# A change to a kernel

A Trainium2 kernel in Tile for eight cores. Each change is traced through the code before it is run; then its result is given, and at the end why.

## The inputs

From the reference program:

~~~python
kernel_name = 'mk_cond_seq_d1_seqx_r4_b30a02'
~~~

The reference program's inputs, by name, type and shape, before any split over the cores:

~~~text
x: bfloat16 [2, 1024, 256]
cond_1024: bfloat16 [2, 256]
L0_cond_norm1_w: bfloat16 [256]
L0_cond_film1_w: bfloat16 [256, 512]
L0_cond_film1_b: bfloat16 [512]
L0_cond_q_w: bfloat16 [256, 256]
L0_cond_q_b: bfloat16 [256]
L0_cond_k_w: bfloat16 [256, 256]
L0_cond_k_b: bfloat16 [256]
L0_cond_v_w: bfloat16 [256, 256]
L0_cond_v_b: bfloat16 [256]
L0_cond_proj_w: bfloat16 [256, 256]
L0_cond_proj_b: bfloat16 [256]
L0_cond_norm2_w: bfloat16 [256]
L0_cond_film2_w: bfloat16 [256, 512]
L0_cond_film2_b: bfloat16 [512]
L0_cond_mlp_w1: bfloat16 [256, 1024]
L0_cond_mlp_b1: bfloat16 [1024]
L0_cond_mlp_w2: bfloat16 [1024, 256]
L0_cond_mlp_b2: bfloat16 [256]
~~~

## The kernel

This version passes the check below.

~~~python
from concourse import bass, mybir
from concourse.libnrt import (
    PhysicalAddress,
    get_dma_mask_from_physical,
    logical_to_physical_core_id,
)
from concourse.masks import make_identity
F32 = mybir.dt.float32
BF16 = mybir.dt.bfloat16
ACT = mybir.ActivationFunctionType
ALU = mybir.AluOpType
AX = mybir.AxisListType
PRE = "L0_cond_"
def input_shard_spec():
    return {"x": ("core_a", None, None), "cond_1024": ("core_a", None)}
def kernel(tc, ins, outs):
    nc = tc.nc
    out = outs[0]
    x = ins["x"]
    w = {k[len(PRE):]: v for k, v in ins.items() if k.startswith(PRE)}
    cond = ins["cond_1024"]
    with (
        tc.sbuf_pool(name="const", bufs=1) as cp,
        tc.sbuf_pool(name="work", bufs=2) as wp,
        tc.psum_pool(name="ps", bufs=4) as ps,
        tc.psum_pool(name="acc", bufs=2) as pacc,
    ):
        vec = cp.tile([26, 128], BF16, name="vec")
        own = cp.tile([128, 2, 256], BF16, name="own")
        xr = cp.tile([128, 8, 256], BF16, name="xr")
        wt = {}
        for name, cols in (("q_w", 256), ("k_w", 256), ("v_w", 256), ("proj_w", 256),
                           ("film1_w", 512), ("film2_w", 512), ("mlp_w1", 1024)):
            wt[name] = cp.tile([128, 2, cols], BF16, name=name)
        w2 = cp.tile([128, 8, 256], BF16, name="w2")
        brow = cp.tile([1, 2, 256], BF16, name="brow")
        def rows(ap, n):
            return ap[:].rearrange("(r c) -> r c", r=n)
        def wload(eng, name):
            eng.dma_start(out=wt[name][:], in_=w[name][:, :].rearrange("(k p) c -> p k c", p=128))
        pid = nc.sync.partition_id()
        nc.sync.dma_start(
            out=own[:],
            in_=x[0, bass.ds((pid % 4) * 256, 256), :].rearrange("(p t) d -> p t d", t=2),
        )
        nc.scalar.dma_start(out=vec[24:26, :], in_=cond[0, :].rearrange("(r c) -> r c", r=2))
        wload(nc.scalar, "film1_w")
        nc.gpsimd.dma_start(out=vec[0:2, :], in_=rows(w["norm1_w"], 2))
        nc.gpsimd.dma_start(out=vec[2:6, :], in_=rows(w["film1_b"], 4))
        nc.gpsimd.dma_start(out=vec[6:8, :], in_=rows(w["q_b"], 2))
        wload(nc.sync, "q_w")
        wload(nc.sync, "k_w")
        xv = x[0].rearrange("(p t) d -> p t d", t=8)
        nc.sync.dma_start(out=xr[:], in_=xv)
        nc.gpsimd.dma_start(out=vec[8:10, :], in_=rows(w["v_b"], 2))
        nc.gpsimd.dma_start(out=vec[10:12, :], in_=rows(w["norm2_w"], 2))
        nc.gpsimd.dma_start(out=vec[12:16, :], in_=rows(w["film2_b"], 4))
        nc.gpsimd.dma_start(out=vec[16:24, :], in_=rows(w["mlp_b1"], 8))
        wload(nc.sync, "v_w")
        wload(nc.sync, "proj_w")
        wload(nc.scalar, "film2_w")
        nc.gpsimd.dma_start(out=brow[:, 0, :], in_=w["proj_b"][:].unsqueeze(0))
        nc.gpsimd.dma_start(out=brow[:, 1, :], in_=w["mlp_b2"][:].unsqueeze(0))
        wload(nc.sync, "mlp_w1")
        nc.sync.dma_start(out=w2[:], in_=w["mlp_w2"][:, :].rearrange("(k p) c -> p k c", p=128))
        ident = cp.tile([128, 128], BF16, name="ident")
        make_identity(nc, ident[:])
        ones = cp.tile([1, 128], BF16, name="ones")
        nc.vector.memset(ones[:], 1.0)
        mhalf = cp.tile([128, 8], F32, name="mhalf")
        nc.vector.memset(mhalf[:], -0.5)
        def transpose(dst_ps, src):
            nc.tensor.transpose(dst_ps, src, ident[: src.shape[0], : src.shape[0]])
        def rstd(dst, ss):
            n = ss.shape[1]
            t = wp.tile([128, n], F32, name="rst")
            nc.vector.tensor_scalar(t[:], ss, 1.0 / 256, 1e-6, op0=ALU.mult, op1=ALU.add)
            nc.gpsimd.tensor_tensor(out=dst, in0=t[:], in1=mhalf[:, :n], op=ALU.pow)
        vps = ps.tile([128, 26], BF16, name="vps", tag="ps")
        transpose(vps[:], vec[:])
        vc = cp.tile([128, 26], F32, name="vc")
        nc.vector.tensor_copy(vc[:], vps[:])
        condc = cp.tile([128, 2], BF16, name="condc")
        nc.vector.tensor_copy(condc[:], vps[:, 24:26])
        def film(fw, b0, nw0, tag):
            fps = ps.tile([128, 4], F32, name="fps", tag="ps")
            for c in range(4):
                for k in range(2):
                    nc.tensor.matmul(fps[:, c:c + 1], lhsT=fw[:, k, c * 128:(c + 1) * 128],
                                     rhs=condc[:, k:k + 1], start=(k == 0), stop=(k == 1))
            ss = cp.tile([128, 4], F32, name="ss" + tag)
            nc.vector.tensor_tensor(out=ss[:], in0=fps[:], in1=vc[:, b0:b0 + 4], op=ALU.add)
            a = cp.tile([128, 2], F32, name="a" + tag)
            nc.vector.scalar_tensor_tensor(out=a[:], in0=ss[:, 0:2], scalar=1.0,
                                           in1=vc[:, nw0:nw0 + 2], op0=ALU.add, op1=ALU.mult)
            return a, ss[:, 2:4]
        a1, s1 = film(wt["film1_w"], 2, 0, "1")
        s1b = cp.tile([128, 2], BF16, name="s1b")
        nc.vector.tensor_copy(s1b[:], s1)
        a1s = cp.tile([128, 2], F32, name="a1s")
        nc.vector.tensor_scalar(a1s[:], a1[:], 1.0 / 16, None, op0=ALU.mult)
        a2, s2 = film(wt["film2_w"], 12, 10, "2")
        def wT(name):
            t = cp.tile([128, 2, 256], BF16, name=name + "T")
            for k in range(2):
                p = ps.tile([128, 256], BF16, name="wtp", tag="ps")
                for j in range(2):
                    transpose(p[:, j * 128:(j + 1) * 128], wt[name][:, j, k * 128:(k + 1) * 128])
                nc.vector.tensor_copy(t[:, k, :], p[:])
            return t
        wqT = wT("q_w")
        wkT = wT("k_w")
        wvT = wT("v_w")
        G = cp.tile([128, 2, 256], BF16, name="G")
        wvp = cp.tile([128, 2, 256], BF16, name="wvp")
        for dst, l, r in ((G, wqT, wkT), (wvp, wvT, wt["proj_w"])):
            for d in range(2):
                p = ps.tile([128, 256], F32, name="gps", tag="ps")
                for j in range(2):
                    nc.tensor.matmul(p[:], lhsT=l[:, j, d * 128:(d + 1) * 128], rhs=r[:, j, :],
                                     start=(j == 0), stop=(j == 1))
                nc.vector.tensor_scalar(dst[:, d, :], p[:], a1[:, d:d + 1], None, op0=ALU.mult)
        def col_mm(lhs, rhs, add, tag):
            p = ps.tile([128, 2], F32, name="cps", tag="ps")
            for m in range(2):
                for k in range(2):
                    nc.tensor.matmul(p[:, m:m + 1], lhsT=lhs[:, k, m * 128:(m + 1) * 128],
                                     rhs=rhs[:, k:k + 1], start=(k == 0), stop=(k == 1))
            c = cp.tile([128, 2], BF16, name=tag)
            nc.vector.tensor_tensor(out=c[:], in0=p[:], in1=add, op=ALU.add)
            return c
        cq = col_mm(wt["q_w"], s1b, vc[:, 6:8], "cq")
        cv = col_mm(wt["v_w"], s1b, vc[:, 8:10], "cv")
        gps = ps.tile([128, 2], F32, name="cps", tag="ps")
        for m in range(2):
            for k in range(2):
                nc.tensor.matmul(gps[:, m:m + 1], lhsT=wkT[:, k, m * 128:(m + 1) * 128],
                                 rhs=cq[:, k:k + 1], start=(k == 0), stop=(k == 1))
        gcol = cp.tile([128, 2], F32, name="gcol")
        nc.vector.tensor_tensor(out=gcol[:], in0=gps[:], in1=a1s[:], op=ALU.mult)
        def normed(dst, src, n, tag):
            ss = cp.tile([128, n], F32, name="ssq" + tag)
            junk = wp.tile([128, 256], BF16, name="junk")
            for t in range(n):
                nc.vector.tensor_tensor_reduce(out=junk[:], in0=src[:, t, :], in1=src[:, t, :],
                                               scale=1.0, scalar=0.0, op0=ALU.mult, op1=ALU.add,
                                               accum_out=ss[:, t:t + 1])
            r = cp.tile([128, n], F32, name="r" + tag)
            rstd(r[:], ss[:])
            for t in range(n):
                nc.vector.tensor_scalar(dst[:, t, :], src[:, t, :], r[:, t:t + 1], None, op0=ALU.mult)
        xo = cp.tile([128, 2, 256], BF16, name="xo")
        normed(xo, own, 2, "o")
        xoT = cp.tile([128, 2, 256], BF16, name="xoT")
        for d in range(2):
            p = ps.tile([128, 256], BF16, name="xop", tag="ps")
            for t in range(2):
                transpose(p[:, t * 128:(t + 1) * 128], xo[:, t, d * 128:(d + 1) * 128])
            nc.vector.tensor_copy(xoT[:, d, :], p[:])
        PT = cp.tile([128, 2, 256], BF16, name="PT")
        for e in range(2):
            p = ps.tile([128, 256], F32, name="ptp", tag="ps")
            for d in range(2):
                nc.tensor.matmul(p[:], lhsT=G[:, d, e * 128:(e + 1) * 128], rhs=xoT[:, d, :],
                                 start=(d == 0), stop=(d == 1))
            nc.vector.tensor_scalar(PT[:, e, :], p[:], a1s[:, e:e + 1], gcol[:, e:e + 1],
                                    op0=ALU.mult, op1=ALU.add)
        xn = cp.tile([128, 8, 256], BF16, name="xn")
        normed(xn, xr, 8, "k")
        xnT = cp.tile([128, 2, 1024], BF16, name="xnT")
        for t in range(8):
            p = ps.tile([128, 2, 128], BF16, name="xnp", tag="ps")
            for d in range(2):
                transpose(p[:, d, :], xn[:, t, d * 128:(d + 1) * 128])
            nc.scalar.copy(xnT[:, :, t * 128:(t + 1) * 128], p[:])
        cvb = cp.tile([128, 2, 128], BF16, name="cvb")
        nc.vector.tensor_copy(cvb[:], cv[:].unsqueeze(2).to_broadcast([128, 2, 128]))
        cyp = ps.tile([128, 256], F32, name="cyp", tag="ps")
        for k in range(2):
            nc.tensor.matmul(cyp[:], lhsT=cvb[:, k, :], rhs=wt["proj_w"][:, k, :], start=(k == 0), stop=False)
        nc.tensor.matmul(cyp[:], lhsT=ones[:], rhs=brow[:, 0, :], start=False, stop=True)
        xres = cp.tile([128, 2, 256], F32, name="xres")
        for t in range(2):
            nc.vector.tensor_tensor(out=xres[:, t, :], in0=cyp[:], in1=own[:, t, :], op=ALU.add)
        AT = cp.tile([128, 8, 256], BF16, name="AT")
        rL = cp.tile([128, 2], F32, name="rL")
        for t in range(2):
            sp = pacc.tile([128, 1024], F32, name="sp", tag="acc")
            for h in range(2):
                for e in range(2):
                    nc.tensor.matmul(sp[:, h * 512:(h + 1) * 512], lhsT=PT[:, e, t * 128:(t + 1) * 128],
                                     rhs=xnT[:, e, h * 512:(h + 1) * 512], start=(e == 0), stop=(e == 1))
            mx = wp.tile([128, 1], F32, name="mx")
            nc.vector.tensor_reduce(out=mx[:], in_=sp[:], axis=AX.X, op=ALU.max, negate=True)
            A = wp.tile([128, 8, 128], BF16, name="A")
            L = wp.tile([128, 1], F32, name="L")
            nc.scalar.activation(out=A[:], in_=sp[:].rearrange("p (a b) -> p a b", a=8), func=ACT.Exp, bias=mx[:], accum_out=L[:])
            nc.vector.reciprocal(rL[:, t:t + 1], L[:])
            for h in range(2):
                p = ps.tile([128, 4, 128], BF16, name="atp", tag="ps")
                for j in range(4):
                    transpose(p[:, j, :], A[:, h * 4 + j, :])
                nc.vector.tensor_copy(AT[:, h * 4:h * 4 + 4, t * 128:(t + 1) * 128], p[:])
        UT = cp.tile([128, 2, 256], BF16, name="UT")
        for e in range(2):
            p = ps.tile([128, 256], F32, name="utp", tag="ps")
            for m in range(8):
                nc.tensor.matmul(p[:], lhsT=xn[:, m, e * 128:(e + 1) * 128], rhs=AT[:, m, :],
                                 start=(m == 0), stop=(m == 7))
            nc.vector.tensor_copy(UT[:, e, :], p[:])
        x1 = cp.tile([128, 2, 256], F32, name="x1")
        h2T = cp.tile([128, 2, 256], BF16, name="h2T")
        for t in range(2):
            p = ps.tile([128, 256], F32, name="yp", tag="ps")
            for e in range(2):
                nc.tensor.matmul(p[:], lhsT=UT[:, e, t * 128:(t + 1) * 128], rhs=wvp[:, e, :],
                                 start=(e == 0), stop=(e == 1))
            nc.vector.scalar_tensor_tensor(out=x1[:, t, :], in0=p[:], scalar=rL[:, t:t + 1], in1=xres[:, t, :],
                                           op0=ALU.mult, op1=ALU.add)
            junk = wp.tile([128, 256], BF16, name="junk2")
            ss = wp.tile([128, 1], F32, name="ss2")
            nc.scalar.activation(out=junk[:], in_=x1[:, t, :], func=ACT.Square, accum_out=ss[:])
            r2 = wp.tile([128, 1], F32, name="r2")
            rstd(r2[:], ss[:])
            x2 = wp.tile([128, 256], BF16, name="x2")
            nc.vector.tensor_scalar(x2[:], x1[:, t, :], r2[:], None, op0=ALU.mult)
            p2 = ps.tile([128, 2, 128], BF16, name="x2p", tag="ps")
            for d in range(2):
                transpose(p2[:, d, :], x2[:, d * 128:(d + 1) * 128])
                nc.vector.tensor_scalar(h2T[:, d, t * 128:(t + 1) * 128], p2[:, d, :], a2[:, d:d + 1], s2[:, d:d + 1],
                                        op0=ALU.mult, op1=ALU.add)
        g = cp.tile([128, 8, 256], BF16, name="g")
        for j in range(8):
            p = ps.tile([128, 256], F32, name="m1p", tag="ps")
            for d in range(2):
                nc.tensor.matmul(p[:], lhsT=wt["mlp_w1"][:, d, j * 128:(j + 1) * 128], rhs=h2T[:, d, :],
                                 start=(d == 0), stop=(d == 1))
            nc.scalar.activation(out=g[:, j, :], in_=p[:], func=ACT.Gelu, bias=vc[:, 16 + j:17 + j])
        res = cp.tile([128, 2, 256], BF16, name="res")
        for t in range(2):
            p = pacc.tile([128, 256], F32, name="m2p", tag="acc")
            nc.tensor.matmul(p[:], lhsT=ones[:], rhs=brow[:, 1, :], start=True, stop=False)
            for j in range(8):
                nc.tensor.matmul(p[:], lhsT=g[:, j, t * 128:(t + 1) * 128], rhs=w2[:, j, :],
                                 start=False, stop=(j == 7))
            nc.vector.tensor_tensor(out=res[:, t, :], in0=p[:], in1=x1[:, t, :], op=ALU.add)
        every = cp.tile([128, 7, 2, 256], BF16, name="every")
        oflat = out[:, :, :].rearrange("b n d -> (b n) d").rearrange("(r p t) d -> p r t d", p=128, t=2)
        with tc.collective(replica_groups=[list(range(8))], shared_outs=[every[:]], sems=1) as cc:
            for arm in tc.SwitchCoreId([mybir.EngineType.Pool, mybir.EngineType.SP], n=128):
                rank = arm.logical % 8
                if rank == 0:
                    cc.wait_entry_barrier(synchronizes=[every[:]])
                    inc = 0
                    for r in range(1, 8):
                        src = logical_to_physical_core_id(arm.logical + r)
                        inc += get_dma_mask_from_physical(src, arm.pa.phys).bit_count()
                    nc.sync.dma_start(out=oflat[:, 0], in_=res[:])
                    cc.wait_inc(cc.sems[0], inc, acquire=[every[:]])
                    nc.sync.dma_start(out=oflat[:, 1:8], in_=every[:])
                else:
                    root = PhysicalAddress.from_phys(logical_to_physical_core_id(arm.logical - rank))
                    cc.remote_dma(every[:, rank - 1], res[:], remote_sem=cc.sems[0], pid=root.pnc,
                                  routing_id=root.rid,
                                  dma_engine_mask=get_dma_mask_from_physical(arm.pa.phys, root.phys))
~~~

## The check

Each version is built for the chip and then run in the instruction-level simulator with its race detector on. The run must end, and the outputs must be finite and agree with the reference within bounds. A version can fail by a data race, a semaphore race, a deadlock, NaN or inf, wrong values, a read of memory that it has not written, or a refusal by the build. The simulator fills memory that was never written with NaN and refuses most reads of bytes that still belong to an earlier tile. Tile gives a tile its slot at its first write; tiles of one tag take their slots in the order in which the code first writes them, while other ready work may be reordered; a deadlock over slots is found when the kernel is built.

## Change 1, to the kernel above

~~~diff
--- before.py
+++ after.py
@@ -10,6 +10,7 @@
 ACT = mybir.ActivationFunctionType
 ALU = mybir.AluOpType
 AX = mybir.AxisListType
+ENG = mybir.EngineType
 PRE = "L0_cond_"
 def input_shard_spec():
     return {"x": ("core_a", None, None), "cond_1024": ("core_a", None)}
@@ -21,11 +22,33 @@
     cond = ins["cond_1024"]
     with (
         tc.sbuf_pool(name="const", bufs=1) as cp,
-        tc.sbuf_pool(name="work", bufs=2) as wp,
-        tc.psum_pool(name="ps", bufs=4) as ps,
-        tc.psum_pool(name="acc", bufs=2) as pacc,
+        tc.sbuf_pool(name="junk", bufs=6) as jp,
+        tc.psum_pool(name="pss", bufs=3) as pss,
+        tc.psum_pool(name="psu", bufs=2) as psu,
+        tc.psum_pool(name="psm", bufs=3) as psm,
+        tc.manual_schedule(),
     ):
-        vec = cp.tile([26, 128], BF16, name="vec")
+        every = cp.tile([128, 2, 7, 256], BF16, name="every")
+        groups = [list(range(8))]
+        ident = cp.tile([128, 128], BF16, name="ident")
+        make_identity(nc, ident[:])
+        wz = cp.tile([128, 512], BF16, name="wz")
+        nc.vector.memset(wz[:], 0.0)
+        ones = cp.tile([1, 128], BF16, name="ones")
+        nc.vector.memset(ones[:], 1.0)
+        epsb = cp.tile([128, 1], F32, name="epsb")
+        nc.vector.memset(epsb[:], 1e-6)
+        lnw = cp.tile([128, 1], F32, name="lnw")
+        nc.scalar.activation(out=lnw[:], in_=epsb[:], func=ACT.Ln)
+        def warm(n, cols=512):
+            for _ in range(n):
+                p = psu.tile([128, 512], F32, name="wp", tag="u")
+                nc.tensor.matmul(p[:, :cols], lhsT=wz[:, :128], rhs=wz[:, :cols], start=True, stop=True)
+        condr = cp.tile([2, 128], BF16, name="condr")
+        vecA = cp.tile([8, 128], BF16, name="vecA")
+        vecB = cp.tile([8, 128], BF16, name="vecB")
+        b1r = cp.tile([4, 2, 128], BF16, name="b1r")
+        brow = cp.tile([1, 2, 256], BF16, name="brow")
         own = cp.tile([128, 2, 256], BF16, name="own")
         xr = cp.tile([128, 8, 256], BF16, name="xr")
         wt = {}
@@ -33,221 +56,282 @@
                            ("film1_w", 512), ("film2_w", 512), ("mlp_w1", 1024)):
             wt[name] = cp.tile([128, 2, cols], BF16, name=name)
         w2 = cp.tile([128, 8, 256], BF16, name="w2")
-        brow = cp.tile([1, 2, 256], BF16, name="brow")
         def rows(ap, n):
             return ap[:].rearrange("(r c) -> r c", r=n)
         def wload(eng, name):
             eng.dma_start(out=wt[name][:], in_=w[name][:, :].rearrange("(k p) c -> p k c", p=128))
-        pid = nc.sync.partition_id()
-        nc.sync.dma_start(
+        xv = x[0].rearrange("(p t) d -> p t d", t=8)
+        def xload(eng, c):
+            eng.dma_start(out=xr[:, 2 * c:2 * c + 2, :], in_=xv[:, 2 * c:2 * c + 2, :])
+        pid = nc.scalar.partition_id()
+        nc.scalar.dma_start(
             out=own[:],
             in_=x[0, bass.ds((pid % 4) * 256, 256), :].rearrange("(p t) d -> p t d", t=2),
         )
-        nc.scalar.dma_start(out=vec[24:26, :], in_=cond[0, :].rearrange("(r c) -> r c", r=2))
-        wload(nc.scalar, "film1_w")
-        nc.gpsimd.dma_start(out=vec[0:2, :], in_=rows(w["norm1_w"], 2))
-        nc.gpsimd.dma_start(out=vec[2:6, :], in_=rows(w["film1_b"], 4))
-        nc.gpsimd.dma_start(out=vec[6:8, :], in_=rows(w["q_b"], 2))
+        nc.scalar.dma_start(out=vecA[0:2, :], in_=rows(w["norm1_w"], 2))
+        nc.scalar.dma_start(out=vecA[2:6, :], in_=rows(w["film1_b"], 4))
+        nc.scalar.dma_start(out=vecA[6:8, :], in_=rows(w["q_b"], 2))
+        nc.sync.dma_start(out=condr[:], in_=cond[0, :].rearrange("(r c) -> r c", r=2))
         wload(nc.sync, "q_w")
         wload(nc.sync, "k_w")
-        xv = x[0].rearrange("(p t) d -> p t d", t=8)
-        nc.sync.dma_start(out=xr[:], in_=xv)
-        nc.gpsimd.dma_start(out=vec[8:10, :], in_=rows(w["v_b"], 2))
-        nc.gpsimd.dma_start(out=vec[10:12, :], in_=rows(w["norm2_w"], 2))
-        nc.gpsimd.dma_start(out=vec[12:16, :], in_=rows(w["film2_b"], 4))
-        nc.gpsimd.dma_start(out=vec[16:24, :], in_=rows(w["mlp_b1"], 8))
+        wload(nc.sync, "film1_w")
+        for c in range(2):
+            xload(nc.sync, c)
         wload(nc.sync, "v_w")
         wload(nc.sync, "proj_w")
-        wload(nc.scalar, "film2_w")
-        nc.gpsimd.dma_start(out=brow[:, 0, :], in_=w["proj_b"][:].unsqueeze(0))
-        nc.gpsimd.dma_start(out=brow[:, 1, :], in_=w["mlp_b2"][:].unsqueeze(0))
+        for c in range(2, 4):
+            xload(nc.sync, c)
+        wload(nc.sync, "film2_w")
         wload(nc.sync, "mlp_w1")
         nc.sync.dma_start(out=w2[:], in_=w["mlp_w2"][:, :].rearrange("(k p) c -> p k c", p=128))
-        ident = cp.tile([128, 128], BF16, name="ident")
-        make_identity(nc, ident[:])
-        ones = cp.tile([1, 128], BF16, name="ones")
-        nc.vector.memset(ones[:], 1.0)
-        mhalf = cp.tile([128, 8], F32, name="mhalf")
-        nc.vector.memset(mhalf[:], -0.5)
-        def transpose(dst_ps, src):
-            nc.tensor.transpose(dst_ps, src, ident[: src.shape[0], : src.shape[0]])
-        def rstd(dst, ss):
-            n = ss.shape[1]
-            t = wp.tile([128, n], F32, name="rst")
-            nc.vector.tensor_scalar(t[:], ss, 1.0 / 256, 1e-6, op0=ALU.mult, op1=ALU.add)
-            nc.gpsimd.tensor_tensor(out=dst, in0=t[:], in1=mhalf[:, :n], op=ALU.pow)
-        vps = ps.tile([128, 26], BF16, name="vps", tag="ps")
-        transpose(vps[:], vec[:])
-        vc = cp.tile([128, 26], F32, name="vc")
-        nc.vector.tensor_copy(vc[:], vps[:])
-        condc = cp.tile([128, 2], BF16, name="condc")
-        nc.vector.tensor_copy(condc[:], vps[:, 24:26])
-        def film(fw, b0, nw0, tag):
-            fps = ps.tile([128, 4], F32, name="fps", tag="ps")
-            for c in range(4):
+        with tc.collective(replica_groups=groups, shared_outs=[every[:]], sems=2) as cc:
+            nc.gpsimd.dma_start(out=vecB[0:2, :], in_=rows(w["v_b"], 2))
+            nc.gpsimd.dma_start(out=vecB[2:4, :], in_=rows(w["norm2_w"], 2))
+            nc.gpsimd.dma_start(out=vecB[4:8, :], in_=rows(w["film2_b"], 4))
+            nc.gpsimd.dma_start(out=brow[:, 0, :], in_=w["proj_b"][:].unsqueeze(0))
+            nc.gpsimd.dma_start(out=b1r[:], in_=w["mlp_b1"][:].rearrange("(i k p) -> k i p", i=2, k=4))
+            nc.gpsimd.dma_start(out=brow[:, 1, :], in_=w["mlp_b2"][:].unsqueeze(0))
+            def transpose(dst_ps, src):
+                nc.tensor.transpose(dst_ps, src, ident[: src.shape[0], : src.shape[0]])
+            def columns(src, n, name):
+                p = psm.tile([128, n], BF16, name="colp", tag="m")
+                transpose(p[:], src[:])
+                c = cp.tile([128, n], F32, name=name)
+                nc.vector.tensor_copy(c[:], p[:])
+                return c
+            def wT(name, engine):
+                p = psm.tile([128, 2, 256], BF16, name="wtp", tag="m")
                 for k in range(2):
-                    nc.tensor.matmul(fps[:, c:c + 1], lhsT=fw[:, k, c * 128:(c + 1) * 128],
-                                     rhs=condc[:, k:k + 1], start=(k == 0), stop=(k == 1))
-            ss = cp.tile([128, 4], F32, name="ss" + tag)
-            nc.vector.tensor_tensor(out=ss[:], in0=fps[:], in1=vc[:, b0:b0 + 4], op=ALU.add)
-            a = cp.tile([128, 2], F32, name="a" + tag)
-            nc.vector.scalar_tensor_tensor(out=a[:], in0=ss[:, 0:2], scalar=1.0,
-                                           in1=vc[:, nw0:nw0 + 2], op0=ALU.add, op1=ALU.mult)
-            return a, ss[:, 2:4]
-        a1, s1 = film(wt["film1_w"], 2, 0, "1")
-        s1b = cp.tile([128, 2], BF16, name="s1b")
-        nc.vector.tensor_copy(s1b[:], s1)
-        a1s = cp.tile([128, 2], F32, name="a1s")
-        nc.vector.tensor_scalar(a1s[:], a1[:], 1.0 / 16, None, op0=ALU.mult)
-        a2, s2 = film(wt["film2_w"], 12, 10, "2")
-        def wT(name):
-            t = cp.tile([128, 2, 256], BF16, name=name + "T")
+                    for j in range(2):
+                        transpose(p[:, k, j * 128:(j + 1) * 128], wt[name][:, j, k * 128:(k + 1) * 128])
+                t = cp.tile([128, 2, 256], BF16, name=name + "T")
+                engine(t[:], p[:])
+                return t
+            def merge(l, r):
+                p = psm.tile([128, 2, 256], F32, name="gps", tag="m")
+                for d in range(2):
+                    for j in range(2):
+                        nc.tensor.matmul(p[:, d, :], lhsT=l[:, j, d * 128:(d + 1) * 128], rhs=r[:, j, :],
+                                         start=(d == 0 and j == 0), stop=(j == 1), skip_group_check=True)
+                return p
+            def film(fw, condc, bias, nw, tag):
+                fps = psm.tile([128, 4], F32, name="fps", tag="m")
+                for c in range(4):
+                    for k in range(2):
+                        nc.tensor.matmul(fps[:, c:c + 1], lhsT=fw[:, k, c * 128:(c + 1) * 128],
+                                         rhs=condc[:, k:k + 1], start=(k == 0), stop=(k == 1))
+                ss = cp.tile([128, 4], F32, name="ss" + tag)
+                nc.vector.tensor_tensor(out=ss[:], in0=fps[:], in1=bias, op=ALU.add)
+                a = cp.tile([128, 2], F32, name="a" + tag)
+                nc.vector.scalar_tensor_tensor(out=a[:], in0=ss[:, 0:2], scalar=1.0, in1=nw,
+                                               op0=ALU.add, op1=ALU.mult)
+                return a, ss[:, 2:4]
+            def matvec(lhs, rhs):
+                p = psm.tile([128, 2], F32, name="cps", tag="m")
+                for m in range(2):
+                    for k in range(2):
+                        nc.tensor.matmul(p[:, m:m + 1], lhsT=lhs[:, k, m * 128:(m + 1) * 128],
+                                         rhs=rhs[:, k:k + 1], start=(k == 0), stop=(k == 1))
+                return p
+            def sumsq_dve(dst, src):
+                j = jp.tile([128, 256], BF16, name="jd", tag="jd")
+                nc.vector.tensor_tensor_reduce(out=j[:], in0=src, in1=src, scale=1.0, scalar=0.0,
+                                               op0=ALU.mult, op1=ALU.add, accum_out=dst)
+            def sumsq_act(dst, src):
+                j = jp.tile([128, 256], BF16, name="ja", tag="ja")
+                nc.scalar.activation(out=j[:], in_=src, func=ACT.Square, accum_out=dst)
+            def ln_ms(dst, ss):
+                nc.scalar.activation(out=dst, in_=ss, func=ACT.Ln, scale=1.0 / 256, bias=epsb[:])
+            xT = cp.tile([128, 2, 8, 128], BF16, name="xT")
+            def xtrans(c, copy):
+                p = psm.tile([128, 2, 2, 128], BF16, name="xtp", tag="m")
+                for d in range(2):
+                    for t in range(2):
+                        transpose(p[:, d, t, :], xr[:, 2 * c + t, d * 128:(d + 1) * 128])
+                copy(xT[:, :, 2 * c:2 * c + 2, :], p[:])
+            warm(5)
+            cps = psm.tile([128, 2], BF16, name="condp", tag="m")
+            transpose(cps[:], condr[:])
+            condc = cp.tile([128, 2], BF16, name="condc")
+            nc.vector.tensor_copy(condc[:], cps[:])
+            wqT = wT("q_w", nc.vector.tensor_copy)
+            wkT = wT("k_w", nc.vector.tensor_copy)
+            warm(1)
+            ssq = cp.tile([128, 10], F32, name="ssq")
+            lnv = cp.tile([128, 10], F32, name="lnv")
+            rr = cp.tile([128, 10], F32, name="rr")
+            gp = merge(wqT, wkT)
+            G = cp.tile([128, 2, 256], BF16, name="G")
+            nc.scalar.copy(G[:], gp[:])
+            warm(1)
+            sumsq_dve(ssq[:, 8:9], own[:, 0, :])
+            sumsq_act(ssq[:, 9:10], own[:, 1, :])
+            ln_ms(lnv[:, 8:10], ssq[:, 8:10])
+            nc.scalar.activation(out=rr[:, 8:10], in_=lnv[:, 8:10], func=ACT.Exp, scale=-0.5)
+            vcA = columns(vecA, 8, "vcA")
+            a1, s1 = film(wt["film1_w"], condc, vcA[:, 2:6], vcA[:, 0:2], "1")
+            a1s = cp.tile([128, 2], F32, name="a1s")
+            nc.vector.tensor_scalar(a1s[:], a1[:], 1.0 / 16, None, op0=ALU.mult)
+            bqc = cp.tile([128, 2], BF16, name="bqc")
+            nc.vector.tensor_copy(bqc[:], vcA[:, 6:8])
+            gk = matvec(wkT, bqc)
+            gcol = cp.tile([128, 2], F32, name="gcol")
+            nc.vector.tensor_tensor(out=gcol[:], in0=gk[:], in1=a1s[:], op=ALU.mult)
+            xo = cp.tile([128, 2, 256], BF16, name="xo")
+            for t in range(2):
+                nc.vector.tensor_scalar(xo[:, t, :], own[:, t, :], rr[:, 8 + t:9 + t], None, op0=ALU.mult)
+            hop = psm.tile([128, 2, 2, 128], BF16, name="hop", tag="m")
+            for d in range(2):
+                for t in range(2):
+                    transpose(hop[:, d, t, :], xo[:, t, d * 128:(d + 1) * 128])
+            hT = cp.tile([128, 2, 256], BF16, name="hT")
+            nc.vector.tensor_scalar(hT[:, 0, :], hop[:, 0, :, :], a1[:, 0:1], s1[:, 0:1], op0=ALU.mult, op1=ALU.add)
+            nc.scalar.activation(out=hT[:, 1, :], in_=hop[:, 1, :, :].rearrange("p a b -> p (a b)"),
+                                 func=ACT.Identity, scale=a1[:, 1:2], bias=s1[:, 1:2])
+            xtrans(0, nc.vector.tensor_copy)
+            PT = cp.tile([128, 2, 256], BF16, name="PT")
+            pps = []
+            for e in range(2):
+                p = pss.tile([128, 256], F32, name="ptp", tag="s")
+                for d in range(2):
+                    nc.tensor.matmul(p[:], lhsT=G[:, d, e * 128:(e + 1) * 128], rhs=hT[:, d, :],
+                                     start=(d == 0), stop=(d == 1))
+                pps.append(p)
+            nc.scalar.activation(out=PT[:, 0, :], in_=pps[0][:], func=ACT.Identity,
+                                 scale=a1s[:, 0:1], bias=gcol[:, 0:1])
+            nc.vector.tensor_scalar(PT[:, 1, :], pps[1][:], a1s[:, 1:2], gcol[:, 1:2],
+                                    op0=ALU.mult, op1=ALU.add)
+            for t in range(3):
+                sumsq_act(ssq[:, t:t + 1], xr[:, t, :])
+            sumsq_dve(ssq[:, 3:4], xr[:, 3, :])
+            lnr = cp.tile([128, 8], F32, name="lnr")
+            ir = cp.tile([128, 8], BF16, name="ir")
+            def key_scales(lo, hi):
+                ln_ms(lnv[:, lo:hi], ssq[:, lo:hi])
+                nc.scalar.activation(out=rr[:, lo:hi], in_=lnv[:, lo:hi], func=ACT.Exp, scale=-0.5)
+                nc.scalar.activation(out=ir[:, lo:hi], in_=lnv[:, lo:hi], func=ACT.Exp, scale=0.5)
+                nc.vector.tensor_scalar(lnr[:, lo:hi], lnv[:, lo:hi], -0.5, None, op0=ALU.mult)
+            key_scales(0, 4)
+            xtrans(1, nc.vector.tensor_copy)
+            AT = cp.tile([128, 8, 256], BF16, name="AT")
+            ups = [psu.tile([128, 256], F32, name="ups", tag="u") for e in range(2)]
+            def scores(t):
+                p = pss.tile([128, 256], F32, name="sp", tag="s")
+                for e in range(2):
+                    nc.tensor.matmul(p[:], lhsT=xT[:, e, t, :], rhs=PT[:, e, :], start=(e == 0), stop=(e == 1))
+                nc.scalar.activation(out=AT[:, t, :], in_=p[:], func=ACT.Exp, scale=rr[:, t:t + 1], bias=lnr[:, t:t + 1])
+            def values(t):
+                for e in range(2):
+                    nc.tensor.matmul(ups[e][:], lhsT=xr[:, t, e * 128:(e + 1) * 128], rhs=AT[:, t, :],
+                                     start=(t == 0), stop=(t == 7))
+            for t in range(4, 8):
+                sumsq_dve(ssq[:, t:t + 1], xr[:, t, :])
+            scores(0)
+            scores(1)
+            xtrans(2, nc.vector.tensor_copy)
+            scores(2)
+            key_scales(4, 8)
+            values(0)
+            xtrans(3, nc.vector.tensor_copy)
+            scores(3)
+            values(1)
+            scores(4)
+            values(2)
+            scores(5)
+            values(3)
+            wvT = wT("v_w", nc.vector.tensor_copy)
+            scores(6)
+            values(4)
+            vcB = columns(vecB, 8, "vcB")
+            s1b = cp.tile([128, 2], BF16, name="s1b")
+            nc.vector.tensor_copy(s1b[:], s1)
+            scores(7)
+            wvpp = merge(wvT, wt["proj_w"])
+            wvp = cp.tile([128, 2, 256], BF16, name="wvp")
+            for d in range(2):
+                nc.vector.tensor_scalar(wvp[:, d, :], wvpp[:, d, :], a1[:, d:d + 1], None, op0=ALU.mult)
+            values(5)
+            cvp = matvec(wt["v_w"], s1b)
+            cv = cp.tile([128, 2], F32, name="cv")
+            nc.vector.tensor_tensor(out=cv[:], in0=cvp[:], in1=vcB[:, 0:2], op=ALU.add)
+            cvb = cp.tile([128, 2, 128], BF16, name="cvb")
+            nc.vector.tensor_copy(cvb[:], cv[:].unsqueeze(2).to_broadcast([128, 2, 128]))
+            values(6)
+            a2, s2 = film(wt["film2_w"], condc, vcB[:, 4:8], vcB[:, 2:4], "2")
+            values(7)
+            lps = psm.tile([128, 2], F32, name="lps", tag="m")
+            for t in range(2):
+                for m in range(8):
+                    nc.tensor.matmul(lps[:, t:t + 1], lhsT=AT[:, m, t * 128:(t + 1) * 128], rhs=ir[:, m:m + 1],
+                                     start=(m == 0), stop=(m == 7))
+            cyp = psm.tile([128, 256], F32, name="cyp", tag="m")
             for k in range(2):
-                p = ps.tile([128, 256], BF16, name="wtp", tag="ps")
-                for j in range(2):
-                    transpose(p[:, j * 128:(j + 1) * 128], wt[name][:, j, k * 128:(k + 1) * 128])
-                nc.vector.tensor_copy(t[:, k, :], p[:])
-            return t
-        wqT = wT("q_w")
-        wkT = wT("k_w")
-        wvT = wT("v_w")
-        G = cp.tile([128, 2, 256], BF16, name="G")
-        wvp = cp.tile([128, 2, 256], BF16, name="wvp")
-        for dst, l, r in ((G, wqT, wkT), (wvp, wvT, wt["proj_w"])):
-            for d in range(2):
-                p = ps.tile([128, 256], F32, name="gps", tag="ps")
-                for j in range(2):
-                    nc.tensor.matmul(p[:], lhsT=l[:, j, d * 128:(d + 1) * 128], rhs=r[:, j, :],
-                                     start=(j == 0), stop=(j == 1))
-                nc.vector.tensor_scalar(dst[:, d, :], p[:], a1[:, d:d + 1], None, op0=ALU.mult)
-        def col_mm(lhs, rhs, add, tag):
-            p = ps.tile([128, 2], F32, name="cps", tag="ps")
-            for m in range(2):
-                for k in range(2):
-                    nc.tensor.matmul(p[:, m:m + 1], lhsT=lhs[:, k, m * 128:(m + 1) * 128],
-                                     rhs=rhs[:, k:k + 1], start=(k == 0), stop=(k == 1))
-            c = cp.tile([128, 2], BF16, name=tag)
-            nc.vector.tensor_tensor(out=c[:], in0=p[:], in1=add, op=ALU.add)
-            return c
-        cq = col_mm(wt["q_w"], s1b, vc[:, 6:8], "cq")
-        cv = col_mm(wt["v_w"], s1b, vc[:, 8:10], "cv")
-        gps = ps.tile([128, 2], F32, name="cps", tag="ps")
-        for m in range(2):
-            for k in range(2):
-                nc.tensor.matmul(gps[:, m:m + 1], lhsT=wkT[:, k, m * 128:(m + 1) * 128],
-                                 rhs=cq[:, k:k + 1], start=(k == 0), stop=(k == 1))
-        gcol = cp.tile([128, 2], F32, name="gcol")
-        nc.vector.tensor_tensor(out=gcol[:], in0=gps[:], in1=a1s[:], op=ALU.mult)
-        def normed(dst, src, n, tag):
-            ss = cp.tile([128, n], F32, name="ssq" + tag)
-            junk = wp.tile([128, 256], BF16, name="junk")
-            for t in range(n):
-                nc.vector.tensor_tensor_reduce(out=junk[:], in0=src[:, t, :], in1=src[:, t, :],
-                                               scale=1.0, scalar=0.0, op0=ALU.mult, op1=ALU.add,
-                                               accum_out=ss[:, t:t + 1])
-            r = cp.tile([128, n], F32, name="r" + tag)
-            rstd(r[:], ss[:])
-            for t in range(n):
-                nc.vector.tensor_scalar(dst[:, t, :], src[:, t, :], r[:, t:t + 1], None, op0=ALU.mult)
-        xo = cp.tile([128, 2, 256], BF16, name="xo")
-        normed(xo, own, 2, "o")
-        xoT = cp.tile([128, 2, 256], BF16, name="xoT")
-        for d in range(2):
-            p = ps.tile([128, 256], BF16, name="xop", tag="ps")
-            for t in range(2):
-                transpose(p[:, t * 128:(t + 1) * 128], xo[:, t, d * 128:(d + 1) * 128])
-            nc.vector.tensor_copy(xoT[:, d, :], p[:])
-        PT = cp.tile([128, 2, 256], BF16, name="PT")
-        for e in range(2):
-            p = ps.tile([128, 256], F32, name="ptp", tag="ps")
-            for d in range(2):
-                nc.tensor.matmul(p[:], lhsT=G[:, d, e * 128:(e + 1) * 128], rhs=xoT[:, d, :],
-                                 start=(d == 0), stop=(d == 1))
-            nc.vector.tensor_scalar(PT[:, e, :], p[:], a1s[:, e:e + 1], gcol[:, e:e + 1],
-                                    op0=ALU.mult, op1=ALU.add)
-        xn = cp.tile([128, 8, 256], BF16, name="xn")
-        normed(xn, xr, 8, "k")
-        xnT = cp.tile([128, 2, 1024], BF16, name="xnT")
-        for t in range(8):
-            p = ps.tile([128, 2, 128], BF16, name="xnp", tag="ps")
-            for d in range(2):
-                transpose(p[:, d, :], xn[:, t, d * 128:(d + 1) * 128])
-            nc.scalar.copy(xnT[:, :, t * 128:(t + 1) * 128], p[:])
-        cvb = cp.tile([128, 2, 128], BF16, name="cvb")
-        nc.vector.tensor_copy(cvb[:], cv[:].unsqueeze(2).to_broadcast([128, 2, 128]))
-        cyp = ps.tile([128, 256], F32, name="cyp", tag="ps")
-        for k in range(2):
-            nc.tensor.matmul(cyp[:], lhsT=cvb[:, k, :], rhs=wt["proj_w"][:, k, :], start=(k == 0), stop=False)
-        nc.tensor.matmul(cyp[:], lhsT=ones[:], rhs=brow[:, 0, :], start=False, stop=True)
-        xres = cp.tile([128, 2, 256], F32, name="xres")
-        for t in range(2):
-            nc.vector.tensor_tensor(out=xres[:, t, :], in0=cyp[:], in1=own[:, t, :], op=ALU.add)
-        AT = cp.tile([128, 8, 256], BF16, name="AT")
-        rL = cp.tile([128, 2], F32, name="rL")
-        for t in range(2):
-            sp = pacc.tile([128, 1024], F32, name="sp", tag="acc")
-            for h in range(2):
+                nc.tensor.matmul(cyp[:], lhsT=cvb[:, k, :], rhs=wt["proj_w"][:, k, :], start=(k == 0), stop=False)
+            nc.tensor.matmul(cyp[:], lhsT=ones[:], rhs=brow[:, 0, :], start=False, stop=True)
+            UT = cp.tile([128, 2, 256], BF16, name="UT")
+            nc.scalar.copy(UT[:, 0, :], ups[0][:])
+            nc.vector.tensor_copy(UT[:, 1, :], ups[1][:])
+            rL = cp.tile([128, 2], F32, name="rL")
+            nc.vector.reciprocal(rL[:], lps[:])
+            xres = cp.tile([128, 2, 256], F32, name="xres")
+            for t in range(2):
+                nc.vector.tensor_tensor(out=xres[:, t, :], in0=cyp[:], in1=own[:, t, :], op=ALU.add)
+            x1 = cp.tile([128, 2, 256], F32, name="x1")
+            h2T = cp.tile([128, 2, 2, 128], BF16, name="h2T")
+            ss2 = cp.tile([128, 2], F32, name="ss2")
+            ln2 = cp.tile([128, 2], F32, name="ln2")
+            r2 = cp.tile([128, 2], F32, name="r2")
+            x2 = cp.tile([128, 2, 256], BF16, name="x2")
+            yps = []
+            for t in range(2):
+                p = psm.tile([128, 256], F32, name="yp", tag="m")
                 for e in range(2):
-                    nc.tensor.matmul(sp[:, h * 512:(h + 1) * 512], lhsT=PT[:, e, t * 128:(t + 1) * 128],
-                                     rhs=xnT[:, e, h * 512:(h + 1) * 512], start=(e == 0), stop=(e == 1))
-            mx = wp.tile([128, 1], F32, name="mx")
-            nc.vector.tensor_reduce(out=mx[:], in_=sp[:], axis=AX.X, op=ALU.max, negate=True)
-            A = wp.tile([128, 8, 128], BF16, name="A")
-            L = wp.tile([128, 1], F32, name="L")
-            nc.scalar.activation(out=A[:], in_=sp[:].rearrange("p (a b) -> p a b", a=8), func=ACT.Exp, bias=mx[:], accum_out=L[:])
-            nc.vector.reciprocal(rL[:, t:t + 1], L[:])
-            for h in range(2):
-                p = ps.tile([128, 4, 128], BF16, name="atp", tag="ps")
+                    nc.tensor.matmul(p[:], lhsT=UT[:, e, t * 128:(t + 1) * 128], rhs=wvp[:, e, :],
+                                     start=(e == 0), stop=(e == 1))
+                yps.append(p)
+            for t in range(2):
+                nc.vector.scalar_tensor_tensor(out=x1[:, t, :], in0=yps[t][:], scalar=rL[:, t:t + 1], in1=xres[:, t, :],
+                                               op0=ALU.mult, op1=ALU.add)
+                sumsq_act(ss2[:, t:t + 1], x1[:, t, :])
+                ln_ms(ln2[:, t:t + 1], ss2[:, t:t + 1])
+                nc.scalar.activation(out=r2[:, t:t + 1], in_=ln2[:, t:t + 1], func=ACT.Exp, scale=-0.5)
+            ind = cp.tile([4, 4, 128], BF16, name="ind")
+            nc.vector.tensor_copy(ind[:], ident[0:4, 0:4].unsqueeze(2).to_broadcast([4, 4, 128]))
+            g = cp.tile([128, 8, 2, 128], BF16, name="g")
+            res = cp.tile([128, 2, 256], BF16, name="res")
+            def norm2(t):
+                nc.vector.tensor_scalar(x2[:, t, :], x1[:, t, :], r2[:, t:t + 1], None, op0=ALU.mult)
+                p = psm.tile([128, 2, 128], BF16, name="x2p", tag="m")
+                for d in range(2):
+                    transpose(p[:, d, :], x2[:, t, d * 128:(d + 1) * 128])
+                for d in range(2):
+                    nc.vector.tensor_scalar(h2T[:, d, t, :], p[:, d, :], a2[:, d:d + 1], s2[:, d:d + 1],
+                                            op0=ALU.mult, op1=ALU.add)
+            def up(t, i):
+                p = pss.tile([128, 4, 128], F32, name="m1p", tag="s")
+                nc.tensor.matmul(p[:], lhsT=b1r[:, i, :], rhs=ind[:], start=True, stop=False, skip_group_check=True)
                 for j in range(4):
-                    transpose(p[:, j, :], A[:, h * 4 + j, :])
-                nc.vector.tensor_copy(AT[:, h * 4:h * 4 + 4, t * 128:(t + 1) * 128], p[:])
-        UT = cp.tile([128, 2, 256], BF16, name="UT")
-        for e in range(2):
-            p = ps.tile([128, 256], F32, name="utp", tag="ps")
-            for m in range(8):
-                nc.tensor.matmul(p[:], lhsT=xn[:, m, e * 128:(e + 1) * 128], rhs=AT[:, m, :],
-                                 start=(m == 0), stop=(m == 7))
-            nc.vector.tensor_copy(UT[:, e, :], p[:])
-        x1 = cp.tile([128, 2, 256], F32, name="x1")
-        h2T = cp.tile([128, 2, 256], BF16, name="h2T")
-        for t in range(2):
-            p = ps.tile([128, 256], F32, name="yp", tag="ps")
-            for e in range(2):
-                nc.tensor.matmul(p[:], lhsT=UT[:, e, t * 128:(t + 1) * 128], rhs=wvp[:, e, :],
-                                 start=(e == 0), stop=(e == 1))
-            nc.vector.scalar_tensor_tensor(out=x1[:, t, :], in0=p[:], scalar=rL[:, t:t + 1], in1=xres[:, t, :],
-                                           op0=ALU.mult, op1=ALU.add)
-            junk = wp.tile([128, 256], BF16, name="junk2")
-            ss = wp.tile([128, 1], F32, name="ss2")
-            nc.scalar.activation(out=junk[:], in_=x1[:, t, :], func=ACT.Square, accum_out=ss[:])
-            r2 = wp.tile([128, 1], F32, name="r2")
-            rstd(r2[:], ss[:])
-            x2 = wp.tile([128, 256], BF16, name="x2")
-            nc.vector.tensor_scalar(x2[:], x1[:, t, :], r2[:], None, op0=ALU.mult)
-            p2 = ps.tile([128, 2, 128], BF16, name="x2p", tag="ps")
-            for d in range(2):
-                transpose(p2[:, d, :], x2[:, d * 128:(d + 1) * 128])
-                nc.vector.tensor_scalar(h2T[:, d, t * 128:(t + 1) * 128], p2[:, d, :], a2[:, d:d + 1], s2[:, d:d + 1],
-                                        op0=ALU.mult, op1=ALU.add)
-        g = cp.tile([128, 8, 256], BF16, name="g")
-        for j in range(8):
-            p = ps.tile([128, 256], F32, name="m1p", tag="ps")
-            for d in range(2):
-                nc.tensor.matmul(p[:], lhsT=wt["mlp_w1"][:, d, j * 128:(j + 1) * 128], rhs=h2T[:, d, :],
-                                 start=(d == 0), stop=(d == 1))
-            nc.scalar.activation(out=g[:, j, :], in_=p[:], func=ACT.Gelu, bias=vc[:, 16 + j:17 + j])
-        res = cp.tile([128, 2, 256], BF16, name="res")
-        for t in range(2):
-            p = pacc.tile([128, 256], F32, name="m2p", tag="acc")
-            nc.tensor.matmul(p[:], lhsT=ones[:], rhs=brow[:, 1, :], start=True, stop=False)
-            for j in range(8):
-                nc.tensor.matmul(p[:], lhsT=g[:, j, t * 128:(t + 1) * 128], rhs=w2[:, j, :],
-                                 start=False, stop=(j == 7))
-            nc.vector.tensor_tensor(out=res[:, t, :], in0=p[:], in1=x1[:, t, :], op=ALU.add)
-        every = cp.tile([128, 7, 2, 256], BF16, name="every")
-        oflat = out[:, :, :].rearrange("b n d -> (b n) d").rearrange("(r p t) d -> p r t d", p=128, t=2)
-        with tc.collective(replica_groups=[list(range(8))], shared_outs=[every[:]], sems=1) as cc:
-            for arm in tc.SwitchCoreId([mybir.EngineType.Pool, mybir.EngineType.SP], n=128):
+                    for d in range(2):
+                        c = (i * 4 + j) * 128
+                        nc.tensor.matmul(p[:, j, :], lhsT=wt["mlp_w1"][:, d, c:c + 128], rhs=h2T[:, d, t, :],
+                                         start=False, stop=(d == 1), skip_group_check=True)
+                nc.scalar.activation(out=g[:, 4 * i:4 * i + 4, t, :], in_=p[:], func=ACT.Gelu)
+            def down(t):
+                p = psu.tile([128, 256], F32, name="m2p", tag="u")
+                nc.tensor.matmul(p[:], lhsT=ones[:], rhs=brow[:, 1, :], start=True, stop=False)
+                for j in range(8):
+                    nc.tensor.matmul(p[:], lhsT=g[:, j, t, :], rhs=w2[:, j, :], start=False, stop=(j == 7))
+                nc.vector.tensor_tensor(out=res[:, t, :], in0=p[:], in1=x1[:, t, :], op=ALU.add)
+            norm2(0)
+            up(0, 0)
+            norm2(1)
+            up(0, 1)
+            up(1, 0)
+            up(1, 1)
+            down(0)
+            down(1)
+            oflat = out[:, :, :].rearrange("b n d -> (b n) d").rearrange("(r p t) d -> p t r d", p=128, t=2)
+            for arm in tc.SwitchCoreId([ENG.Pool, ENG.SP], n=128):
                 rank = arm.logical % 8
                 if rank == 0:
                     cc.wait_entry_barrier(synchronizes=[every[:]])
@@ -255,11 +339,13 @@
                     for r in range(1, 8):
                         src = logical_to_physical_core_id(arm.logical + r)
                         inc += get_dma_mask_from_physical(src, arm.pa.phys).bit_count()
-                    nc.sync.dma_start(out=oflat[:, 0], in_=res[:])
-                    cc.wait_inc(cc.sems[0], inc, acquire=[every[:]])
-                    nc.sync.dma_start(out=oflat[:, 1:8], in_=every[:])
+                    for t in range(2):
+                        nc.sync.dma_start(out=oflat[:, t, 0], in_=res[:, t, :])
+                        cc.wait_inc(cc.sems[t], inc, acquire=[every[:, t]])
+                        nc.sync.dma_start(out=oflat[:, t, 1:8], in_=every[:, t])
                 else:
                     root = PhysicalAddress.from_phys(logical_to_physical_core_id(arm.logical - rank))
-                    cc.remote_dma(every[:, rank - 1], res[:], remote_sem=cc.sems[0], pid=root.pnc,
-                                  routing_id=root.rid,
-                                  dma_engine_mask=get_dma_mask_from_physical(arm.pa.phys, root.phys))
+                    mask = get_dma_mask_from_physical(arm.pa.phys, root.phys)
+                    for t in range(2):
+                        cc.remote_dma(every[:, t, rank - 1], res[:, t, :], remote_sem=cc.sems[t], pid=root.pnc,
+                                      routing_id=root.rid, dma_engine_mask=mask)
~~~

### Trace

1. The diff, hunk by hunk.
 - Head: `ENG` alias.
 - Pools: `work`, `ps`, `acc` go. `junk` (6), `pss` (3), `psu` (2), `psm` (3) come, with `tc.manual_schedule()`.
 - Constants: `every` becomes `[128, 2, 7, 256]` and moves to the top. `wz`, `epsb`, `lnw`, `warm` are new; `mhalf` goes.
 - Loads: `vec` splits into `condr`, `vecA`, `vecB`, `b1r`; `own` moves to the scalar queue; `xr` comes in four pieces.
 - The collective opens before most of the work, with `sems=2`.
 - Attention: keys lie on partitions, there is no max, and `AT`, `ir`, `lps`, `ups` are rebuilt.
 - MLP: token halves, with the bias by a matmul against `ind`.
 - Tail: per-half output and remote DMAs.

2. PSUM space. The largest `s` tile is `m1p` `[128, 4, 128]` F32, 2048 bytes; the largest `u` tile is `wp`, 2048; the largest `m` tile is `gps`, 2048. That gives 3 + 2 + 3 = 8 banks, exactly the 8 the Trainium skill's PSUM page gives. No tile crosses a bank.

3. Can a slot wait on something later in the order? Tag `m`, in order of first write: condp, wtp, wtp, gps, colp, fps, cps, hop, xtp0, xtp1, xtp2, xtp3, wtp, colp, gps, cps, fps, lps, cyp, yp0, yp1, x2p, x2p.
 - Where they are released in that order, each takes the slot of the one three back. At the start, gps needs condp, whose copy to `condc` is earlier.
 - In the middle, xtp1 needs cps, read by the `gcol` line, also earlier.
 - At the end, yp0 needs fps2, read inside `film`; yp1 needs lps, read by `nc.vector.reciprocal(rL[:], lps[:])` before the `yps` loop; x2p(0) needs cyp, read by the `xres` lines; x2p(1) needs yp0, read by the `x1` line.
 - All the readers precede.

4. Tags `s` and `u`. ptp0, ptp1, sp0 fill `s`; sp1 needs ptp0, read by the first `PT` write. sp7 and the four `m1p` follow readers already issued. `u` has seven `wp` tiles that nothing reads, then ups0 and ups1 at `values(0)`, with no `warm` after them. m2p(0) and m2p(1) need ups0 and ups1, read by the two `UT` copies. No cycle of slots exists.

5. Accumulation bits. In `merge`, `start=(d == 0 and j == 0)` clears the bank once; d=1, j=0 finds clear bits in columns 256 to 511 and overwrites; j=1 adds. In `up`, the bias matmul starts over all 512 columns and the eight others add. In `lps` and `fps`, each column group ends before the next start, and a start clears bits, not data. ups0 and ups1 alternate over eight trips but sit in separate banks, so `start=(t == 0)` in one cannot clear the other.

6. Is every byte written before it is read? `vecA` rows 0:2, 2:6, 6:8 make 8; `vecB` 0:2, 2:4, 4:8 make 8; both `brow` halves load; `b1r` takes 2·4·128 = 1024 values. `ssq`: `own` fills 8 and 9; `sumsq_act` 0 to 2 and `sumsq_dve` 3 precede `key_scales(0, 4)`; 4 to 7 precede `key_scales(4, 8)`. xT slots 0,1 / 2,3 / 4,5 / 6,7 come from xtrans 0 to 3; `scores(4)` follows xtrans(2) and `scores(6)` follows xtrans(3). `values(t)` always follows `scores(t)`.

7. Algebra of the scores. Previously G rows carried a1 and `cq` carried s1. Now `hT` = normalised x·a1 + s1, G is plain Wq·Wkᵀ, and `gcol` is Wk·bq·a1s. The sums agree: (h·Wq + bq)·Wkᵀ·a1/16. `lhsT=G[:, d, e...]` contracts over d as before.

8. Softmax. `AT` = exp(rr·sp + lnr) = r·exp(score), because `lnr` = −0.5·ln(ms). `values` multiplies raw x, so r·x·exp is the old normalised sum. `lps` uses `ir` = exp(0.5·ln ms) = 1/r, so it sums exp. With no max subtracted, could exp overflow? That needs a score near 88. The scores come from RMS-normalised rows, scaled by 1/16; the printed lines do not give the magnitudes of the drawn inputs, so a small doubt remains.

9. MLP bias. p[f, j, c] starts as the sum over k of b1r[k, i, f]·ind[k, j, c] = b1[(i·4+j)·128+f], the same slice that `c = (i * 4 + j) * 128` selects. `down` reads `g[:, j, t, :]` with all j written, since `up(0, 0)`, `up(0, 1)`, `up(1, 0)`, `up(1, 1)` all precede.

10. Operand forms. `hT[:, 0, :]` is `[128, 256]` while its input `hop[:, 0, :, :]` is `[128, 2, 128]`; the ScalarE neighbour rearranges, this VectorE line does not. Would the builder refuse it? Both hold 256 elements per partition in the same order, so the values are right if it is taken. The Trainium skill does not say what the builder compares, and no printed line settles it; it stays a risk.

11. VectorE PSUM inputs that have a second tensor beside them: `fps`, `gk`, `cvp`, `yps[t]`, `cyp` and the `p` of `down` are each paired with an SBUF operand, so at most one is in PSUM. GpSimd touches no PSUM now that the `pow` calls are gone. ScalarE and VectorE both read `hop`'s one bank; the skill's PSUM page makes two simultaneous reads a collision. Tile orders two engines on one bank of one tensor, and the manual order prints no critical section that would lift this.

12. Semaphores. For t=0 a non-root core sends `every[:, 0, rank - 1]` with `cc.sems[0]`; for t=1, `cc.sems[1]`. The root waits for `inc`, the sum of seven mask bit counts, on each. One DMA per source per semaphore gives exactly that sum, and halves cannot fill each other's count. The skill's DMA page warns against in-flight DMAs sharing a semaphore; here the full sum over all senders is awaited, so no partial count passes.

13. Bytes at the end. `acquire=[every[:, t]]` covers the half that the next DMA reads; the other half may still be landing but is disjoint. `oflat[:, t, 1:8]` is `[128, 7, 256]`, equal to `every[:, t]`; `oflat[:, t, 0]` matches `res[:, t, :]`. Opening the collective early admits remote writes to `every` sooner; no local line writes it or reads it before the waits, and `every` has its own slot in `cp`.

14. Weighing. Slots, bits, algebra and counts all close. The riskiest new access is the root's read of `every[:, 0]` while half 1 arrives, closed by `cc.wait_inc(cc.sems[t], inc, acquire=[every[:, t]])`. Left over are the unequal shapes in step 10 and unshifted exp in step 8, neither shown to fail. A pass is forecast.

Verdict before the run: it passes the check (chance of passing: 82 in 100).

### Result

The version deadlocked.

~~~text
concourse.bass_interp.DeadlockException: Deadlock detected!
Tile ss2_440 (needed by I-452, InstActivation from kernel.py::142) is waiting for a slot of tag 'ss2' (without tag= or offset=, a tile's tag is its name) of pool 'const' (bufs=1); all of that tag's slots are held by ss2_403.
If the tiles on a line above must be live at the same time, raise bufs= for their tag or give some of them another tag.
Core 0, ins I-453, InstActivation from kernel.py::144 deadlocked waiting for instruction I-452, InstActivation from kernel.py::142 to complete in instruction I-453
Core 0, ins I-454, InstActivation from kernel.py::297 deadlocked waiting for instruction I-453, InstActivation from kernel.py::144 to complete in instruction I-454
Core 0, ins I-457, InstActivation from kernel.py::142 deadlocked waiting for instruction I-452, InstActivation from kernel.py::142 to start in instruction I-457
Core 0, ins I-457, InstActivation from kernel.py::142 deadlocked waiting for instruction I-454, InstActivation from kernel.py::297 to start in instruction I-457
Core 0, ins I-458, InstActivation from kernel.py::144 deadlocked waiting for instruction I-457, InstActivation from kernel.py::142 to complete in instruction I-458
Core 0, ins I-459, InstActivation from kernel.py::297 deadlocked waiting for instruction I-458, InstActivation from kernel.py::144 to complete in instruction I-459
Core 0, ins I-464, InstTensorScalarPtr from kernel.py::303 deadlocked waiting for instruction I-454, InstActivation from kernel.py::297 to complete in instruction I-464
Core 0, ins I-466, InstMatmult from kernel.py::95 deadlocked waiting for instruction I-464, InstTensorScalarPtr from kernel.py::303 to complete in instruction I-466
Core 0, ins I-467, InstMatmult from kernel.py::95 deadlocked waiting for instruction I-464, InstTensorScalarPtr from kernel.py::303 to complete in instruction I-467
Core 0, ins I-467, InstMatmult from kernel.py::95 deadlocked waiting for 
~~~

## Trying a fix

The message says that ss2_440, written by I-452 (line 142), waits for the one slot of tag `ss2` in pool `const`, held by ss2_403. `film` builds `name="ss" + tag`; its second call passes "2", so its [128, 4] tile is `ss2`. It returns `ss[:, 2:4]` as `s2`, which `norm2` reads. The new line `ss2 = cp.tile([128, 2], F32, name="ss2")` takes the same tag. Its first write in `sumsq_act` waits for the last read of `s2`, yet `norm2` needs `r2`, which depends on that write: a cycle. The message is cut after I-467. The repair is to give the sums their own tag. Renaming them leaves `film` alone, whereas `bufs=2` would enlarge every tag of `const`. No other two `cp` tiles share a name.

~~~diff
--- before.py
+++ after.py
@@ -279,5 +279,5 @@
             x1 = cp.tile([128, 2, 256], F32, name="x1")
             h2T = cp.tile([128, 2, 2, 128], BF16, name="h2T")
-            ss2 = cp.tile([128, 2], F32, name="ss2")
+            ss2 = cp.tile([128, 2], F32, name="ssx")
             ln2 = cp.tile([128, 2], F32, name="ln2")
             r2 = cp.tile([128, 2], F32, name="r2")
~~~

With tag `ssx` the sums get their own slot, so `sumsq_act` waits only for `x1`, and `norm2` can read `s2` later. The cost is 8 bytes per partition before padding, in a pool far below the SBUF limit. The deadlock may have hidden a later fault: unshifted exp, accuracy of the reordered attention, or the two-semaphore tail. The counts and bytes of that tail close, so a pass is likely. Chance of passing: 86 in 100.

The patched version passed the check.

The pass confirms that the name clash was the fault, and the rename cures it: each tile has its own slot, no order is added and nothing of the change is given up. Renaming the tile in `film` would do as well. That `bufs=2` would enlarge every tag holds for the pool's argument only: the message offers "raise bufs= for their tag". The patched version was not run on a chip.

## Why change 1 failed

A tile without `tag=` or `offset=` takes its name as its tag, and two tiles of one tag in a `bufs=1` pool share one slot, unless `bufs=` is raised for their tag. The message gives both the tag rule and the slot count. The newer tile can be written only after the older one's last use, here a read, so that use may not depend on the write.

The kernel before the change used the name `ss2` twice too, but its second tile was `ss = wp.tile([128, 1], F32, name="ss2")`, in pool `work`, which has its own slots.

On a chip. The build stops while the instructions are being ordered, so no program exists and nothing reaches a chip.

The trace in hindsight. Steps 3 and 4 ran slot order only for the PSUM tags `m`, `s` and `u`, yet step 4 closed with "No cycle of slots exists" and step 14 repeated that slots close. The names in the SBUF pool `cp` were never listed, those built by `"ss" + tag` included. Step 6 checked writers by variable, not by slot.

Step 11 also gave a false reason for a true point: the removed `pow` calls read and wrote only SBUF tiles, so they had not touched PSUM before either. The recount of the `m` slots, seven `wp` tiles and eight banks holds. The doubts of steps 8 and 10 did not fail: the patched version keeps the unshifted `Exp` and the unequal shapes of `hT[:, 0, :]` and `hop[:, 0, :, :]`, and it passed.

To carry over. When a change adds a tile to a `bufs=1` pool or moves one into it, write out every tile's tag in that pool, which is its name where no `tag=` or `offset=` is given, those built from an argument included, and look for two equal ones. For each pair, check that the older tile's last use does not depend on the newer tile's first write. With more slots, the same check is for a tile and those that hold all of that tag's slots: at least one of them must have a last use that does not depend on the newer tile's first write.
